# First full version of the audio-tower kernel: patch embedding, eight-head attention with shifted exponentials, and routed expert FFN on hand-placed semaphores

A Trainium2 kernel in raw Bass, reviewed for correctness before it was run.

## The reference

~~~python
import numpy as np
import jax
import jax.numpy as jnp
def _softmax(x, axis=-1):
    return jax.nn.softmax(x, axis=axis)
def _gelu(x):
    return jax.nn.gelu(x, approximate=True)
def _silu(x):
    return jax.nn.silu(x)
def _sigmoid(x):
    return jax.nn.sigmoid(x)
def _layernorm(x, axis=-1, eps=1e-05):
    m = jnp.mean(x, axis=axis, keepdims=True)
    v = jnp.var(x, axis=axis, keepdims=True)
    return (x - m) / jnp.sqrt(v + eps)
def _scatter_add(tgt, idx, src, axis=0):
    return tgt.at[idx].add(src)
def _segment_sum(src, seg, n):
    return jax.ops.segment_sum(src, seg, n)
kernel_name = 'mk_audio_tower_d1_tok_audfeat512_r4_428c8b'
def setup_inputs(seed: int=0):
    np.random.seed(seed)
    _w = jnp.asarray
    def _rec_inputs():
        import jax
        import jax.numpy as jnp
        _rk = jax.random.key(seed)
        x = 7.22013e-05 + 1.00017 * jax.random.normal(jax.random.fold_in(_rk, 1), (16, 512, 128), jnp.float32)
        return x
    x = _rec_inputs()
    def _L0_tok_setup():
        import jax, jax.numpy as jnp
        import numpy as np
        PATCH_SIZES = [8, 16, 32]
        STRIDE_RATIO = 0.5
        CTX = 512
        NUM_FEATURES = 128
        D_MODEL = 128
        BATCH = 32
        def _n_patches(p):
            s = max(1, int(p * STRIDE_RATIO))
            return (CTX - p) // s + 1
        def _extract_patches(x, patch_size, stride):
            n = (x.shape[1] - patch_size) // stride + 1
            idx = jnp.arange(n)[:, None] * stride + jnp.arange(patch_size)[None, :]
            w = x[:, idx, :]
            return w.reshape(x.shape[0], n, patch_size * x.shape[2])
        def _forward(x, W0, b0, pos0, W1, b1, pos1, W2, b2, pos2, scale_emb):
            params = [(W0, b0, pos0), (W1, b1, pos1), (W2, b2, pos2)]
            outs = []
            for i, (p, (W, b, pos)) in enumerate(zip(PATCH_SIZES, params)):
                s = max(1, int(p * STRIDE_RATIO))
                pt = _extract_patches(x, p, s)
                y = jnp.einsum('bnk,dk->bnd', pt, W) + b
                n = pt.shape[1]
                y = y + pos[:, :n, :] + scale_emb[i]
                outs.append(y)
            return jnp.concatenate(outs, axis=1)
        key = jax.random.key(seed)
        ks = jax.random.split(key, 12)
        inp = {'x': jax.random.normal(ks[0], (BATCH, CTX, NUM_FEATURES), dtype=jnp.float32)}
        for i, p in enumerate(PATCH_SIZES):
            k_in = p * NUM_FEATURES
            n = _n_patches(p)
            inp[f'W{i}'] = jax.random.normal(ks[1 + 3 * i], (D_MODEL, k_in), dtype=jnp.float32) / np.sqrt(k_in)
            inp[f'b{i}'] = jax.random.normal(ks[2 + 3 * i], (D_MODEL,), dtype=jnp.float32) / np.sqrt(k_in)
            inp[f'pos{i}'] = 0.02 * jax.random.normal(ks[3 + 3 * i], (1, n, D_MODEL), dtype=jnp.float32)
        inp['scale_emb'] = jax.random.normal(ks[10], (len(PATCH_SIZES), D_MODEL), dtype=jnp.float32)
        return inp
    _L0_tok_all = _L0_tok_setup()
    _L0_tok_in = {k: v for k, v in _L0_tok_all.items() if k in ('W0', 'b0', 'pos0', 'W1', 'b1', 'pos1', 'W2', 'b2', 'pos2', 'scale_emb')}
    del _L0_tok_all
    def _L0_attn_setup():
        import jax, jax.numpy as jnp
        import numpy as np
        from math import sqrt
        key = jax.random.key(seed)
        k1, k2, k3, k4 = jax.random.split(key, 4)
        bs, N, D, H = (2, 1024, 128, 8)
        z = jax.random.normal(k1, (bs, N, D), dtype=jnp.float32)
        w_qkv = jax.random.normal(k2, (3 * D, D), dtype=jnp.float32) * (1.0 / sqrt(D))
        w_agg = jax.random.normal(k3, (D, D), dtype=jnp.float32) * (1.0 / sqrt(D))
        b_agg = jax.random.normal(k4, (D,), dtype=jnp.float32) * 0.01
        return {'z': z, 'w_qkv': w_qkv, 'w_agg': w_agg, 'b_agg': b_agg}
    _L0_attn_all = _L0_attn_setup()
    _L0_attn_in = {k: v for k, v in _L0_attn_all.items() if k in ('w_qkv', 'w_agg', 'b_agg')}
    del _L0_attn_all
    def _L0_ffn_setup():
        import jax, jax.numpy as jnp
        import numpy as np
        NUM_EXPERTS = 8
        TOP_K = 2
        key = jax.random.key(seed)
        k0, k1, k2, k3, k4 = jax.random.split(key, 5)
        sl, bs, hs, ffn = (512, 2, 128, 512)
        T = sl * bs
        x = jax.random.normal(k0, (sl, bs, hs), jnp.float32)
        expert_weights = jax.random.uniform(k1, (T, TOP_K), jnp.float32)
        expert_indices = jax.random.randint(k2, (T, TOP_K), 0, NUM_EXPERTS)
        w1 = jax.random.normal(k3, (NUM_EXPERTS, hs, ffn), jnp.float32) * hs ** (-0.5)
        w2 = jax.random.normal(k4, (NUM_EXPERTS, ffn, hs), jnp.float32) * ffn ** (-0.5)
        return dict(x=x, expert_weights=expert_weights, expert_indices=expert_indices, w1=w1, w2=w2)
    _L0_ffn_all = _L0_ffn_setup()
    _L0_ffn_in = {k: v for k, v in _L0_ffn_all.items() if k in ('expert_weights', 'expert_indices', 'w1', 'w2')}
    del _L0_ffn_all
    return {'x': x, 'L0_tok_W0': _L0_tok_in['W0'], 'L0_tok_b0': _L0_tok_in['b0'], 'L0_tok_pos0': _L0_tok_in['pos0'], 'L0_tok_W1': _L0_tok_in['W1'], 'L0_tok_b1': _L0_tok_in['b1'], 'L0_tok_pos1': _L0_tok_in['pos1'], 'L0_tok_W2': _L0_tok_in['W2'], 'L0_tok_b2': _L0_tok_in['b2'], 'L0_tok_pos2': _L0_tok_in['pos2'], 'L0_tok_scale_emb': _L0_tok_in['scale_emb'], 'L0_attn_w_qkv': _L0_attn_in['w_qkv'], 'L0_attn_w_agg': _L0_attn_in['w_agg'], 'L0_attn_b_agg': _L0_attn_in['b_agg'], 'L0_ffn_expert_weights': _L0_ffn_in['expert_weights'], 'L0_ffn_expert_indices': _L0_ffn_in['expert_indices'], 'L0_ffn_w1': _L0_ffn_in['w1'], 'L0_ffn_w2': _L0_ffn_in['w2']}
def reference(x, L0_tok_W0, L0_tok_b0, L0_tok_pos0, L0_tok_W1, L0_tok_b1, L0_tok_pos1, L0_tok_W2, L0_tok_b2, L0_tok_pos2, L0_tok_scale_emb, L0_attn_w_qkv, L0_attn_w_agg, L0_attn_b_agg, L0_ffn_expert_weights, L0_ffn_expert_indices, L0_ffn_w1, L0_ffn_w2):
    import jax
    import jax.numpy as jnp
    def _L0_tok_ref(x, W0, b0, pos0, W1, b1, pos1, W2, b2, pos2, scale_emb):
        import jax, jax.numpy as jnp
        import numpy as np
        PATCH_SIZES = [8, 16, 32]
        STRIDE_RATIO = 0.5
        CTX = 512
        NUM_FEATURES = 128
        D_MODEL = 128
        BATCH = 32
        def _n_patches(p):
            s = max(1, int(p * STRIDE_RATIO))
            return (CTX - p) // s + 1
        def _extract_patches(x, patch_size, stride):
            n = (x.shape[1] - patch_size) // stride + 1
            idx = jnp.arange(n)[:, None] * stride + jnp.arange(patch_size)[None, :]
            w = x[:, idx, :]
            return w.reshape(x.shape[0], n, patch_size * x.shape[2])
        def _forward(x, W0, b0, pos0, W1, b1, pos1, W2, b2, pos2, scale_emb):
            params = [(W0, b0, pos0), (W1, b1, pos1), (W2, b2, pos2)]
            outs = []
            for i, (p, (W, b, pos)) in enumerate(zip(PATCH_SIZES, params)):
                s = max(1, int(p * STRIDE_RATIO))
                pt = _extract_patches(x, p, s)
                y = jnp.einsum('bnk,dk->bnd', pt, W) + b
                n = pt.shape[1]
                y = y + pos[:, :n, :] + scale_emb[i]
                outs.append(y)
            return jnp.concatenate(outs, axis=1)
        return _forward(x, W0, b0, pos0, W1, b1, pos1, W2, b2, pos2, scale_emb)
    def _L0_attn_ref(z, w_qkv, w_agg, b_agg):
        import jax, jax.numpy as jnp
        import numpy as np
        from math import sqrt
        bs, N, D = z.shape
        H = 8
        Dh = D // H
        qkv = jnp.einsum('bnd,ed->bne', z, w_qkv).reshape(bs, N, 3, H, Dh)
        q, k, v = jnp.moveaxis(qkv, 2, 0)
        q = q.transpose(0, 2, 1, 3)
        k = k.transpose(0, 2, 1, 3)
        v = v.transpose(0, 2, 1, 3)
        scores = jnp.einsum('bhnd,bhmd->bhnm', q, k) / sqrt(Dh)
        attn = jax.nn.softmax(scores, axis=-1)
        sa = jnp.einsum('bhnm,bhmd->bhnd', attn, v)
        sa = sa.transpose(0, 2, 1, 3).reshape(bs, N, H * Dh)
        out = jnp.einsum('bnd,ed->bne', sa, w_agg) + b_agg
        return out
    def _L0_ffn_ref(x, expert_weights, expert_indices, w1, w2):
        import jax, jax.numpy as jnp
        import numpy as np
        NUM_EXPERTS = 8
        TOP_K = 2
        in_shape = x.shape
        hs = in_shape[-1]
        x_flat = x.reshape(-1, hs)
        T = x_flat.shape[0]
        flat_ids = expert_indices.reshape(-1)
        order = jnp.argsort(flat_ids)
        bin_ids = flat_ids[order]
        token_ids = order // TOP_K
        xg = x_flat[token_ids]
        y = jnp.zeros_like(xg)
        for e in range(NUM_EXPERTS):
            h = jax.nn.gelu(xg @ w1[e], approximate=False)
            y = jnp.where((bin_ids == e)[:, None], h @ w2[e], y)
        w = expert_weights.reshape(-1)[order][:, None]
        out = jnp.zeros((T, hs), x.dtype).at[token_ids].add(w * y)
        return out.reshape(in_shape)
    h = _L0_tok_ref(x, L0_tok_W0, L0_tok_b0, L0_tok_pos0, L0_tok_W1, L0_tok_b1, L0_tok_pos1, L0_tok_W2, L0_tok_b2, L0_tok_pos2, L0_tok_scale_emb)
    h = h + _L0_attn_ref(_layernorm(h, axis=-1), L0_attn_w_qkv, L0_attn_w_agg, L0_attn_b_agg)
    h = h + _L0_ffn_ref(_layernorm(h, axis=-1), L0_ffn_expert_weights, L0_ffn_expert_indices, L0_ffn_w1, L0_ffn_w2)
    return h
_drawn_inputs = setup_inputs
def setup_inputs(seed=0):
    import zlib
    import numpy as np
    out = dict(_drawn_inputs(seed))
    spreads = {}
    factors = {'L0_tok_b0': 3.687,
     'L0_tok_pos0': 6.07,
     'L0_tok_b1': 5.791,
     'L0_tok_pos1': 8.0,
     'L0_tok_b2': 8.0,
     'L0_tok_pos2': 8.0,
     'L0_attn_b_agg': 8.0}
    for name, (base, spread) in spreads.items():
        noise = np.random.default_rng([zlib.crc32(name.encode()), seed]).standard_normal(out[name].shape)
        drawn = base * np.exp(spread * noise) if base else spread * noise
        out[name] = jnp.asarray(drawn.astype(out[name].dtype))
    for name, factor in factors.items():
        out[name] = (out[name] * factor).astype(out[name].dtype)
    return out
~~~

## The kernel

A first version; none has passed the check yet.

The kernel computes the whole layer on one core with raw engine programs. Patch embedding runs as tap-wise matmuls for groups of four batches. Attention is software-pipelined so that stage 1 of batch b+1 overlaps stage 2 of batch b, with scores formed from hi/lo float32r operands and the row maximum folded in as an extra contraction row. Tokens are ranked per expert, then scattered into 128-row slots, passed through a double-buffered expert loop, gathered back and combined.

~~~python
from contextlib import ExitStack
import concourse.bass as bass
from concourse import mybir
F32 = mybir.dt.float32
F32R = mybir.dt.float32r
I32 = mybir.dt.int32
U32 = mybir.dt.uint32
ALU = mybir.AluOpType
ACT = mybir.ActivationFunctionType
AX_X = mybir.AxisListType.X
P = 128
BATCH, CTX = 16, 512
PATCHES = (8, 16, 32)
N_SCALE = tuple((CTX - p) // (p // 2) + 1 for p in PATCHES)
N_AT = (0, N_SCALE[0], N_SCALE[0] + N_SCALE[1])
N = sum(N_SCALE)
N0, N1 = P, N - P
NE = N + 1
TAPS = sum(PATCHES)
TAP_AT = (0, PATCHES[0], PATCHES[0] + PATCHES[1])
R4 = 4
GROUP = 4
HEADS, DH = 8, 16
HALF = HEADS // 2
EPS = 1e-5
T_FFN, TOP_K, EXPERTS, FFN = 1024, 2, 8, 512
TJ = T_FFN // P
COLS = TJ * TOP_K
FC = FFN // P
N_TILES = T_FFN * TOP_K // P + EXPERTS - 1
TILE_N = (N0, N1)
C_IDENT, C_SEL, C_TRI, C_ONES, C_IOTA, C_THR, C_LT, C_TILE, C_KONE, C_END = (
    0, P, P + 16 * P, P + 17 * P, P + 18 * P, P + 19 * P, P + 20 * P, P + 20 * P + 64,
    P + 20 * P + 64 + N_TILES * EXPERTS, P + 20 * P + 64 + N_TILES * EXPERTS + 1)
MAX_ROW = 48
def build(nc, x, wt, pos, bias, wqkv, wagg, bagg, consts, ew, ei, w1, w2, out):
    with ExitStack() as ctx:
        def sb(name, shape, dt=F32):
            return ctx.enter_context(nc.sbuf_tensor(name, shape, dt))
        def sem(name):
            return ctx.enter_context(nc.semaphore(name))
        x_sb = sb("x_sb", [P, BATCH, R4, CTX // R4])
        wt_sb = sb("wt_sb", [P, TAPS, P])
        pos_sb = sb("pos_sb", [P, N])
        bias_sb = sb("bias_sb", [P, 6])
        comb = sb("comb", [P, N])
        wqkv_sb = sb("wqkv_sb", [P, 3 * P])
        wagg_sb = sb("wagg_sb", [P, P])
        bagg_sb = sb("bagg_sb", [P, P])
        c_sb = sb("c_sb", [P, C_END])
        sel_r = sb("sel_r", [P, 4, 4, P], F32R)
        ident_r = sb("ident_r", [P, P], F32R)
        hT = sb("hT", [P, GROUP, N])
        h_sb = sb("h_sb", [P, 2, P])
        hb = sb("hb", [P, 2, 2, P])
        stats = sb("stats", [P, 2, 6])
        mv = sb("mv", [P, 2, 2])
        var_eps = sb("var_eps", [P, 2])
        rstd = sb("rstd", [P, 2])
        eps_t = sb("eps_t", [P, TJ])
        mhalf_t = sb("mhalf_t", [P, TJ])
        z_sb = sb("z_sb", [P, 2, P])
        zT = sb("zT", [P, N])
        qk_hi = sb("qk_hi", [P, 2, NE], F32R)
        qk_lo = sb("qk_lo", [P, 2, NE], F32R)
        v_aug = sb("v_aug", [P, 2, 2, HEADS, 32])
        q_st = sb("q_st", [P, HALF, NE], F32R)
        k_st = sb("k_st", [P, HALF, NE], F32R)
        nmax = sb("nmax", [P, 2, HALF, P], F32R)
        probs = sb("probs", [P, 2, 2, 2, 2, NE])
        o_raw = sb("o_raw", [P, 2, N])
        rden = sb("rden", [P, 2, HEADS])
        o_sb = sb("o_sb", [P, 2, P])
        o_T = sb("o_T", [P, N])
        h1 = sb("h1", [P, 2, 2, P])
        w1_sb = sb("w1_sb", [P, EXPERTS, FFN])
        w2_sb = sb("w2_sb", [P, EXPERTS, FC, P])
        ew_sb = sb("ew_sb", [P, TJ, TOP_K])
        ei_sb = sb("ei_sb", [P, TJ, TOP_K], I32)
        ei_f = sb("ei_f", [P, COLS])
        onehot = sb("onehot", [P, COLS, EXPERTS])
        before = sb("before", [P, COLS + 1, EXPERTS])
        rank = sb("rank", [P, COLS, EXPERTS])
        cmp_t = sb("cmp_t", [P, EXPERTS, 16])
        tiles_e = sb("tiles_e", [P, EXPERTS])
        lt_t = sb("lt_t", [P, EXPERTS, EXPERTS])
        base_e = sb("base_e", [P, EXPERTS])
        end_e = sb("end_e", [P, EXPERTS])
        base_s = sb("base_s", [P, EXPERTS])
        slot_f = sb("slot_f", [P, COLS])
        slot_u = sb("slot_u", [P, COLS], U32)
        te_t = sb("te_t", [P, N_TILES, EXPERTS])
        te_f = sb("te_f", [P, N_TILES])
        te_i = sb("te_i", [P, N_TILES], I32)
        zero = sb("zero", [P, P])
        h1m = sb("h1m", [P, TJ, P])
        stats2 = sb("stats2", [P, TJ, 6])
        mv2 = sb("mv2", [P, TJ, 2])
        var_eps2 = sb("var_eps2", [P, TJ])
        rstd2 = sb("rstd2", [P, TJ])
        z2 = sb("z2", [P, TJ, P])
        zs = sb("zs", [P, 2, P])
        zsT = sb("zsT", [P, 2, P])
        hid = sb("hid", [P, 2, FFN])
        hidT = sb("hidT", [P, 2, FC, P])
        y_sb = sb("y_sb", [P, 2, P])
        g_sb = sb("g_sb", [P, COLS, P])
        tok_ps = ctx.enter_context(nc.psum_tensor("tok_ps", [P, 2, 512], F32))
        s_ps = ctx.enter_context(nc.psum_tensor("s_ps", [P, 4, 512], F32))
        m_ps = ctx.enter_context(nc.psum_tensor("m_ps", [P, 2, 512], F32))
        z_dram = nc.dram_tensor("z_slots", (N_TILES * P, P), F32, kind="Internal").ap()
        y_dram = nc.dram_tensor("y_slots", (N_TILES * P, P), F32, kind="Internal").ap()
        ident = c_sb[:, C_IDENT:C_IDENT + P]
        out_rows = out.rearrange("b n d -> (b n) d")
        consts_in, small_in, idx_in = sem("consts_in"), sem("small_in"), sem("idx_in")
        x_in = [sem(f"x_in{g}") for g in range(BATCH // GROUP)]
        wt_in = [sem(f"wt_in{s}") for s in range(3)]
        w1_in, w2_in = sem("w1_in"), sem("w2_in")
        zero_set, z_cleared = sem("zero_set"), sem("z_cleared")
        pads_set, psum_set = sem("pads_set"), sem("psum_set")
        consts_r = sem("consts_r")
        comb_step, comb_ready = sem("comb_step"), sem("comb_ready")
        tok_done, hT_ready = sem("tok_done"), sem("hT_ready")
        h_turned, h_ready = sem("h_turned"), sem("h_ready")
        stats_ready, mv_ready = sem("stats_ready"), sem("mv_ready")
        eps_added, rstd_ready, hb_ready = sem("eps_added"), sem("rstd_ready"), sem("hb_ready")
        z_ready, z_turned, zT_ready = sem("z_ready"), sem("z_turned"), sem("zT_ready")
        qk_done, v_done = sem("qk_done"), sem("v_done")
        hi_ready, lo_ready, v_ready = sem("hi_ready"), sem("lo_ready"), sem("v_ready")
        stacked, q_st_ready, k_st_ready = sem("stacked"), sem("q_st_ready"), sem("k_st_ready")
        s1_done, max_ready = sem("s1_done"), sem("max_ready")
        max_placed, q_shifted = sem("max_placed"), sem("q_shifted")
        s2_done, probs_ready = sem("s2_done"), sem("probs_ready")
        pv_done, o_raw_ready, o_turned = sem("pv_done"), sem("o_raw_ready"), sem("o_turned")
        rden_ready, o_ready, on_turned, oT_ready = (
            sem("rden_ready"), sem("o_ready"), sem("on_turned"), sem("oT_ready"))
        agg_done, h1_ready = sem("agg_done"), sem("h1_ready")
        stored, h1_free = sem("stored"), sem("h1_free")
        route = sem("route")
        onehot_ready, counted = sem("onehot_ready"), sem("counted")
        routed = sem("routed")
        h1m_in, stats2_ready, mv2_ready = sem("h1m_in"), sem("stats2_ready"), sem("mv2_ready")
        eps2_added, rstd2_ready, z2_ready = sem("eps2_added"), sem("rstd2_ready"), sem("z2_ready")
        scattered = sem("scattered")
        zs_in = [sem("zs_in0"), sem("zs_in1")]
        zs_turned, zsT_ready = sem("zs_turned"), sem("zsT_ready")
        hid_done, hid_ready = sem("hid_done"), sem("hid_ready")
        hid_turned, hidT_ready = sem("hid_turned"), sem("hidT_ready")
        y_done, y_ready = sem("y_done"), sem("y_ready")
        y_out = [sem("y_out0"), sem("y_out1")]
        gathered = sem("gathered")
        combine = sem("combine")
        final_out = sem("final_out")
        block = ctx.enter_context(nc.Block())
        @block.sync
        def _(sp):
            def load_x(g):
                gs = slice(GROUP * g, GROUP * (g + 1))
                sp.dma_start(x_sb[:, gs], x[:, gs]).then_inc(x_in[g], 16)
            def load_wt(s):
                ts = slice(TAP_AT[s], TAP_AT[s] + PATCHES[s])
                sp.dma_start(wt_sb[:, ts], wt[:, ts]).then_inc(wt_in[s], 16)
            load_wt(0)
            load_x(0)
            sp.dma_start(c_sb[:], consts).then_inc(consts_in, 16)
            load_wt(1)
            load_wt(2)
            for dst, src in ((pos_sb, pos), (bias_sb, bias), (wqkv_sb, wqkv), (wagg_sb, wagg), (bagg_sb, bagg)):
                sp.dma_start(dst[:], src).then_inc(small_in, 16)
            sp.dma_start(ei_sb[:], ei.rearrange("(j p) k -> p j k", p=P)).then_inc(idx_in, 16)
            sp.dma_start(ew_sb[:], ew.rearrange("(j p) k -> p j k", p=P)).then_inc(idx_in, 16)
            load_x(1)
            load_x(2)
            load_x(3)
            sp.dma_start(w1_sb[:], w1.rearrange("e h f -> h e f")).then_inc(w1_in, 16)
            sp.dma_start(w2_sb[:], w2.rearrange("e (c p) d -> p e c d", p=P)).then_inc(w2_in, 16)
            sp.wait_ge(zero_set, 1)
            sp.dma_start(z_dram.rearrange("(i p) d -> p i d", p=P),
                         zero[:].unsqueeze(1).to_broadcast([P, N_TILES, P])).then_inc(z_cleared, 16)
            def store_h1(b, par):
                sp.wait_ge(h1_ready, b + 1)
                sp.dma_start(out[bass.ds(b, 1), 0:N0, :].squeeze(0) if not isinstance(b, int) else out[b, 0:N0, :],
                             h1[:, par, 0, :]).then_inc(stored, 16)
                sp.dma_start(out[bass.ds(b, 1), N0:N, :].squeeze(0) if not isinstance(b, int) else out[b, N0:N, :],
                             h1[0:N1, par, 1, :]).then_inc(stored, 16)
                sp.wait_ge(stored, b * 32 + 32)
                sp.sem_inc(h1_free, 1)
            with sp.Fori(0, BATCH // 2) as i:
                for par in range(2):
                    store_h1(i * 2 + par, par)
            sp.dma_start(h1m[:], out_rows[0:T_FFN].rearrange("(j p) d -> p j d", p=P)).then_inc(h1m_in, 16)
            sp.wait_ge(scattered, 16 * COLS)
            def load_zs(i, par):
                sp.dma_start(zs[:, par, :], z_dram[bass.ds(i * P, P), :]).then_inc(zs_in[par], 16)
            def store_y(i, par):
                sp.wait_ge(y_ready, i + 1)
                sp.dma_start(y_dram[bass.ds(i * P, P), :], y_sb[:, par, :]).then_inc(y_out[par], 16)
            load_zs(0, 0)
            load_zs(1, 1)
            def step(i, par, more):
                if more:
                    sp.wait_ge(zs_turned, i + 1)
                    load_zs(i + 2, par)
                store_y(i, par)
            with sp.Fori(0, (N_TILES - 3) // 2) as k:
                for par in range(2):
                    step(k * 2 + par, par, True)
            step(N_TILES - 3, (N_TILES - 3) % 2, True)
            step(N_TILES - 2, (N_TILES - 2) % 2, False)
            step(N_TILES - 1, (N_TILES - 1) % 2, False)
            sp.wait_ge(combine, COLS)
            sp.dma_start(out_rows[0:T_FFN].rearrange("(j p) d -> p j d", p=P), h1m[:]).then_inc(final_out, 16)
            sp.wait_ge(final_out, 16)
        @block.gpsimd
        def _(pool):
            g = nc.gpsimd
            g.memset(zero[:], 0.0).then_inc(zero_set, 1)
            pool.sem_inc(h1_free, 2)
            g.memset(eps_t[:], EPS)
            g.memset(mhalf_t[:], -0.5)
            g.memset(qk_hi[:, :, N:NE].bitcast(F32), 0.0)
            g.memset(qk_lo[:, :, N:NE].bitcast(F32), 0.0)
            g.memset(nmax[:].bitcast(F32), 0.0)
            g.memset(v_aug[:], 0.0).then_inc(pads_set, 1)
            pool.wait_ge(pads_set, 1)
            g.memset(v_aug[:, :, :, :, DH:DH + 1], 1.0).then_inc(pads_set, 1)
            def stage1(b, par):
                pool.wait_ge(mv_ready, b * 2 + 2)
                g.tensor_tensor(var_eps[:], mv[:, :, 1], eps_t[:, 0:2], ALU.add).then_inc(eps_added, 1)
                pool.wait_ge(eps_added, b + 1)
                g.tensor_tensor(rstd[:], var_eps[:], mhalf_t[:, 0:2], ALU.pow).then_inc(rstd_ready, 1)
                pool.wait_ge(h_ready, b + 1)
                g.tensor_tensor(hb[:, par], h_sb[:], bagg_sb[:].unsqueeze(1).to_broadcast([P, 2, P]),
                                ALU.add).then_inc(hb_ready, 1)
            pool.wait_ge(small_in, 16 * 5)
            with pool.Fori(0, BATCH // 2) as i:
                for par in range(2):
                    stage1(i * 2 + par, par)
            pool.wait_ge(mv2_ready, TJ)
            g.tensor_tensor(var_eps2[:], mv2[:, :, 1], eps_t[:], ALU.add).then_inc(eps2_added, 1)
            pool.wait_ge(eps2_added, 1)
            g.tensor_tensor(rstd2[:], var_eps2[:], mhalf_t[:], ALU.pow).then_inc(rstd2_ready, 1)
            pool.wait_ge(routed, 1)
            pool.wait_ge(z_cleared, 16)
            for j in range(TJ):
                pool.wait_ge(z2_ready, j + 1)
                for k in range(TOP_K):
                    c = j * TOP_K + k
                    g.indirect_dma_start(
                        z_dram, bass.IndirectOffsetOnAxis(ap=slot_u[:, c:c + 1], axis=0),
                        z2[:, j, :], None).then_inc(scattered, 16)
            for par in range(2):
                pool.wait_ge(y_out[par], 16 * ((N_TILES + 1 - par) // 2))
            for c in range(COLS):
                g.indirect_dma_start(
                    g_sb[:, c, :], None, y_dram,
                    bass.IndirectOffsetOnAxis(ap=slot_u[:, c:c + 1], axis=0)).then_inc(gathered, 16)
        @block.scalar
        def _(act):
            s = nc.scalar
            def stage1_head(b):
                act.wait_ge(h_turned, b + 1)
                s.copy(h_sb[:], m_ps[:, 0, 0:2 * P].rearrange("p (t d) -> p t d", t=2)).then_inc(h_ready, 1)
            def stage1_zT(b):
                act.wait_ge(z_turned, b + 1)
                s.copy(zT[:], m_ps[:, 1, 0:N]).then_inc(zT_ready, 1)
            def stage1_hi(b):
                act.wait_ge(qk_done, b + 1)
                s.copy(qk_hi[:, :, 0:N], m_ps[:, 0, 0:2 * N].rearrange("p (w n) -> p w n", w=2)).then_inc(hi_ready, 1)
            def stage1_v(b, par):
                act.wait_ge(v_done, b + 1)
                s.copy(v_aug[:, par, :, :, 0:DH],
                       m_ps[:, 1, 0:2 * P].rearrange("p (t h d) -> p t h d", t=2, h=HEADS)).then_inc(v_ready, 1)
            def stage1_stack(b):
                act.wait_ge(stacked, b * 2 + 1)
                s.copy(q_st[:].rearrange("p (a j) n -> p a (j n)", a=2), s_ps[:, 0:2, 0:2 * NE]).then_inc(q_st_ready, 1)
                act.wait_ge(stacked, b * 2 + 2)
                s.activation(k_st[:].rearrange("p (a j) n -> p a (j n)", a=2), s_ps[:, 2:4, 0:2 * NE],
                             ACT.Identity, bias=c_sb[:, C_KONE:C_KONE + 1]).then_inc(k_st_ready, 1)
            def exps(b, t):
                for f in range(2):
                    act.wait_ge(s2_done, b * 4 + (2 * t + f + 1))
                    n = TILE_N[t]
                    s.activation(probs[0:n, t, f].rearrange("p r j n -> p r (j n)"),
                                 s_ps[0:n, 2 * f:2 * f + 2, 0:2 * NE], ACT.Exp,
                                 scale=DH ** -0.5).then_inc(probs_ready, 1)
            def stage2_oraw(b):
                act.wait_ge(pv_done, b + 1)
                s.copy(o_raw[:], m_ps[:, 0, 0:2 * N].rearrange("p (r n) -> p r n", r=2)).then_inc(o_raw_ready, 1)
            def stage2_oT(b):
                act.wait_ge(on_turned, b + 1)
                s.copy(o_T[:], m_ps[:, 0, 0:N]).then_inc(oT_ready, 1)
            def stage1(b, par):
                stage1_head(b)
                stage1_zT(b)
                stage1_hi(b)
                stage1_v(b, par)
                stage1_stack(b)
            def slot(b, par):
                stage1_head(b + 1)
                stage1_zT(b + 1)
                exps(b, 0)
                stage1_hi(b + 1)
                exps(b, 1)
                stage1_v(b + 1, 1 - par)
                stage2_oraw(b)
                stage1_stack(b + 1)
                stage2_oT(b)
            act.wait_ge(pads_set, 2)
            act.wait_ge(consts_in, 16)
            stage1(0, 0)
            with act.Fori(0, BATCH // GROUP - 1) as g:
                for j in range(GROUP):
                    slot(g * GROUP + j, j % 2)
            for b in range(BATCH - GROUP, BATCH - 1):
                slot(b, b % 2)
            exps(BATCH - 1, 0)
            exps(BATCH - 1, 1)
            stage2_oraw(BATCH - 1)
            stage2_oT(BATCH - 1)
            def gelu(i, par):
                act.wait_ge(hid_done, i + 1)
                s.activation(hid[:, par, :], s_ps[:, par, :], ACT.Gelu).then_inc(hid_ready, 1)
            with act.Fori(0, N_TILES // 2) as k:
                for par in range(2):
                    gelu(k * 2 + par, par)
            gelu(N_TILES - 1, (N_TILES - 1) % 2)
        @block.vector
        def _(dve):
            v = nc.vector
            v.memset(m_ps[:], 0.0).then_inc(psum_set, 1)
            dve.wait_ge(consts_in, 16)
            v.tensor_copy(ident_r[:], ident).then_inc(consts_r, 1)
            v.tensor_copy(sel_r[:].rearrange("p a j m -> p (a j m)"),
                          c_sb[:, C_SEL:C_SEL + 16 * P]).then_inc(consts_r, 1)
            dve.wait_ge(small_in, 16 * 5)
            for i in range(3):
                v.tensor_scalar(comb[:, N_AT[i]:N_AT[i] + N_SCALE[i]], pos_sb[:, N_AT[i]:N_AT[i] + N_SCALE[i]],
                                bias_sb[:, i:i + 1], bias_sb[:, 3 + i:4 + i], ALU.add, ALU.add).then_inc(comb_ready, 1)
            dve.wait_ge(comb_ready, 3)
            steps = [0]
            def link(ins):
                steps[0] += 1
                ins.then_inc(route, 1)
                dve.wait_ge(route, steps[0])
            dve.wait_ge(idx_in, 32)
            link(v.tensor_copy(ei_f[:], ei_sb[:].rearrange("p j k -> p (j k)")))
            v.tensor_tensor(onehot[:], ei_f[:].unsqueeze(2).to_broadcast([P, COLS, EXPERTS]),
                            c_sb[:, C_IOTA:C_IOTA + P].rearrange("p (c e) -> p c e", e=EXPERTS),
                            ALU.is_equal).then_inc(onehot_ready, 1)
            link(v.memset(before[:, 0, :], 0.0))
            dve.wait_ge(counted, 2)
            for c in range(COLS):
                link(v.tensor_tensor(before[:, c + 1, :], before[:, c, :],
                                     s_ps[:, 1, c * EXPERTS:(c + 1) * EXPERTS], ALU.add))
            total = before[:, COLS, :]
            link(v.tensor_tensor(cmp_t[:], total.unsqueeze(2).to_broadcast([P, EXPERTS, 16]),
                                 c_sb[:, C_THR:C_THR + P].rearrange("p (e m) -> p e m", m=16), ALU.is_gt))
            link(v.tensor_reduce(tiles_e[:], cmp_t[:], AX_X, ALU.add))
            link(v.tensor_tensor(lt_t[:], tiles_e[:].unsqueeze(1).to_broadcast([P, EXPERTS, EXPERTS]),
                                 c_sb[:, C_LT:C_LT + 64].rearrange("p (e f) -> p e f", f=EXPERTS), ALU.mult))
            link(v.tensor_reduce(base_e[:], lt_t[:], AX_X, ALU.add))
            link(v.tensor_tensor(end_e[:], base_e[:], tiles_e[:], ALU.add))
            link(v.tensor_scalar(base_s[:], base_e[:], float(P), None, ALU.mult))
            link(v.tensor_tensor(rank[:], before[:, 0:COLS, :],
                                 s_ps[:, 0, 0:P].rearrange("p (c e) -> p c e", e=EXPERTS), ALU.add))
            link(v.tensor_tensor(rank[:], rank[:], base_s[:].unsqueeze(1).to_broadcast([P, COLS, EXPERTS]), ALU.add))
            link(v.tensor_tensor(rank[:], rank[:], onehot[:], ALU.mult))
            link(v.tensor_reduce(slot_f[:], rank[:], AX_X, ALU.add))
            link(v.tensor_copy(slot_u[:], slot_f[:]))
            link(v.tensor_tensor(te_t[:], end_e[:].unsqueeze(1).to_broadcast([P, N_TILES, EXPERTS]),
                                 c_sb[:, C_TILE:C_TILE + N_TILES * EXPERTS].rearrange("p (i e) -> p i e", e=EXPERTS),
                                 ALU.is_le))
            link(v.tensor_reduce(te_f[:], te_t[:], AX_X, ALU.add))
            v.tensor_scalar(te_i[:], te_f[:], float(EXPERTS - 1), None, ALU.min).then_inc(routed, 1)
            def hT_evac(g):
                dve.wait_ge(tok_done, g * 3 + 3)
                for i, src in enumerate((tok_ps[:, 0, 0:GROUP * N_SCALE[0]],
                                         tok_ps[:, 1, 0:GROUP * N_SCALE[1]],
                                         tok_ps[:, 1, GROUP * N_SCALE[1]:GROUP * (N_SCALE[1] + N_SCALE[2])])):
                    a, n = N_AT[i], N_SCALE[i]
                    v.tensor_tensor(hT[:, :, a:a + n], src.rearrange("p (b n) -> p b n", b=GROUP),
                                    comb[:, a:a + n].unsqueeze(1).to_broadcast([P, GROUP, n]),
                                    ALU.add).then_inc(hT_ready, 1)
            def stage1_stats(b):
                dve.wait_ge(h_ready, b + 1)
                for t in range(2):
                    v.bn_stats(stats[:, t, :], h_sb[:, t, :]).then_inc(stats_ready, 1)
                dve.wait_ge(stats_ready, b * 2 + 2)
                dve.wait_ge(consts_in, 16)
                for t in range(2):
                    v.bn_aggr(mv[:, t, :], stats[:, t, :]).then_inc(mv_ready, 1)
            def stage1_z(b):
                dve.wait_ge(rstd_ready, b + 1)
                for t in range(2):
                    v.tensor_scalar(z_sb[:, t, :], h_sb[:, t, :], mv[:, t, 0:1], rstd[:, t:t + 1],
                                    ALU.subtract, ALU.mult).then_inc(z_ready, 1)
            def stage1_lo(b):
                dve.wait_ge(hi_ready, b + 1)
                v.tensor_tensor(qk_lo[:, :, 0:N], m_ps[:, 0, 0:2 * N].rearrange("p (w n) -> p w n", w=2),
                                qk_hi[:, :, 0:N].bitcast(F32), ALU.subtract).then_inc(lo_ready, 1)
            def stage1_max(b, t):
                n = TILE_N[t]
                for f in range(2):
                    dve.wait_ge(s1_done, b * 4 + (2 * t + f + 1))
                    dst = nmax[0:n, t, 2 * f:2 * f + 2, :].rearrange("p j (r m) -> p r j m", r=2)[:, :, :, MAX_ROW]
                    src = s_ps[0:n, 2 * f:2 * f + 2, 0:2 * NE].rearrange("p r (j n) -> p r j n", j=2)[:, :, :, 0:N]
                    v.tensor_reduce(dst, src, AX_X, ALU.max, negate=True).then_inc(max_ready, 1)
            def stage2_shift(b):
                dve.wait_ge(max_placed, b + 1)
                qv = q_st[:].rearrange("p (a j) n -> p a (j n)", a=2)
                v.tensor_tensor(qv, s_ps[:, 0:2, 0:2 * NE], qv.bitcast(F32), ALU.add).then_inc(q_shifted, 1)
            def stage2_norm(b):
                dve.wait_ge(o_turned, b + 1)
                for t in range(2):
                    n = TILE_N[t]
                    o = m_ps[0:n, 1, 256 * t:256 * (t + 1)].rearrange("p (h e) -> p h e", e=32)
                    v.reciprocal(rden[0:n, t, :], o[:, :, DH]).then_inc(rden_ready, 1)
                dve.wait_ge(rden_ready, b * 2 + 2)
                for t in range(2):
                    n = TILE_N[t]
                    o = m_ps[0:n, 1, 256 * t:256 * (t + 1)].rearrange("p (h e) -> p h e", e=32)
                    v.tensor_tensor(o_sb[0:n, t, :].rearrange("p (h d) -> p h d", d=DH), o[:, :, 0:DH],
                                    rden[0:n, t, :].unsqueeze(2).to_broadcast([n, HEADS, DH]),
                                    ALU.mult).then_inc(o_ready, 1)
            def stage2_h1(b, par):
                dve.wait_ge(agg_done, b + 1)
                dve.wait_ge(hb_ready, b + 1)
                dve.wait_ge(h1_free, b + 1)
                v.tensor_tensor(h1[:, par], m_ps[:, 1, 0:2 * P].rearrange("p (t d) -> p t d", t=2),
                                hb[:, par], ALU.add).then_inc(h1_ready, 1)
            def stage1(b):
                stage1_stats(b)
                stage1_z(b)
                stage1_lo(b)
                stage1_max(b, 0)
                stage1_max(b, 1)
            def slot(b, par, j, g=None):
                if j == GROUP - 1 and g is not None:
                    hT_evac(g + 1)
                stage1_stats(b + 1)
                stage2_shift(b)
                stage1_z(b + 1)
                stage1_lo(b + 1)
                stage2_norm(b)
                stage1_max(b + 1, 0)
                stage1_max(b + 1, 1)
                stage2_h1(b, par)
            hT_evac(0)
            stage1(0)
            with dve.Fori(0, BATCH // GROUP - 1) as g:
                for j in range(GROUP):
                    slot(g * GROUP + j, j % 2, j, g)
            for b in range(BATCH - GROUP, BATCH - 1):
                slot(b, b % 2, 0)
            stage2_shift(BATCH - 1)
            stage2_norm(BATCH - 1)
            stage2_h1(BATCH - 1, 1)
            dve.wait_ge(h1m_in, 16)
            for j in range(TJ):
                v.bn_stats(stats2[:, j, :], h1m[:, j, :]).then_inc(stats2_ready, 1)
            for j in range(TJ):
                dve.wait_ge(stats2_ready, j + 1)
                v.bn_aggr(mv2[:, j, :], stats2[:, j, :]).then_inc(mv2_ready, 1)
            dve.wait_ge(rstd2_ready, 1)
            for j in range(TJ):
                v.tensor_scalar(z2[:, j, :], h1m[:, j, :], mv2[:, j, 0:1], rstd2[:, j:j + 1],
                                ALU.subtract, ALU.mult).then_inc(z2_ready, 1)
            def zsT_evac(i, par):
                dve.wait_ge(zs_turned, i + 1)
                v.tensor_copy(zsT[:, par, :], m_ps[:, 0, 0:P]).then_inc(zsT_ready, 1)
            def hidT_evac(i, par):
                dve.wait_ge(hid_turned, i + 1)
                v.tensor_copy(hidT[:, par].rearrange("p c s -> p (c s)"), s_ps[:, 2 + par, :]).then_inc(hidT_ready, 1)
            def y_evac(i, par, old=True):
                dve.wait_ge(y_done, i + 1)
                if old:
                    dve.wait_ge(y_out[par], (i - par) * 8)
                v.tensor_copy(y_sb[:, par, :], m_ps[:, 1, 0:P]).then_inc(y_ready, 1)
            def step(i, par, more_z, more_h, old=True):
                if more_z:
                    zsT_evac(i + 2, par)
                y_evac(i, par, old)
                if more_h:
                    hidT_evac(i + 1, 1 - par)
            zsT_evac(0, 0)
            zsT_evac(1, 1)
            hidT_evac(0, 0)
            step(0, 0, True, True, False)
            step(1, 1, True, True, False)
            with dve.Fori(1, (N_TILES - 3) // 2) as k:
                for par in range(2):
                    step(k * 2 + par, par, True, True)
            step(N_TILES - 3, (N_TILES - 3) % 2, True, True)
            step(N_TILES - 2, (N_TILES - 2) % 2, False, True)
            step(N_TILES - 1, (N_TILES - 1) % 2, False, False)
            dve.wait_ge(gathered, 16 * COLS)
            for k in range(TOP_K):
                if k:
                    dve.wait_ge(combine, TJ)
                for j in range(TJ):
                    v.scalar_tensor_tensor(out=h1m[:, j, :], in0=g_sb[:, j * TOP_K + k, :],
                                           scalar=ew_sb[:, j, k:k + 1], in1=h1m[:, j, :],
                                           op0=ALU.mult, op1=ALU.add).then_inc(combine, 1)
        @block.tensor
        def _(pe):
            def tok(g, lo, hi):
                for c in range(lo, hi):
                    i = 0 if c < TAP_AT[1] else 1 if c < TAP_AT[2] else 2
                    t = c - TAP_AT[i]
                    st = PATCHES[i] // 2 // R4
                    q0, n = t // R4, N_SCALE[i]
                    xs = x_sb[:, bass.ds(g * GROUP, GROUP), t % R4, q0:q0 + (n - 1) * st + 1:st]
                    o0 = 0 if i < 2 else GROUP * N_SCALE[1]
                    dst = tok_ps[:, min(i, 1), o0:o0 + GROUP * n].rearrange("p (b n) -> p b n", b=GROUP)
                    mm = pe.matmul(dst, wt_sb[:, c, :], xs, start=(t == 0), stop=(t == PATCHES[i] - 1))
                    if t == PATCHES[i] - 1:
                        mm.then_inc(tok_done, 1)
            def h_turn(b, j, g=None):
                if g is not None:
                    pe.wait_ge(hT_ready, g * 3 + 3)
                pe.transpose(m_ps[:, 0, 0:P], hT[:, j, 0:N0], ident)
                pe.transpose(m_ps[0:N1, 0, P:2 * P], hT[:, j, N0:N], ident).then_inc(h_turned, 1)
            def z_turn(b):
                pe.wait_ge(z_ready, b * 2 + 2)
                pe.transpose(m_ps[:, 1, 0:N0], z_sb[:, 0, :], ident)
                pe.transpose(m_ps[:, 1, N0:N], z_sb[0:N1, 1, :], ident[0:N1, 0:N1]).then_inc(z_turned, 1)
            def project(b):
                pe.wait_ge(zT_ready, b + 1)
                for w in range(2):
                    mm = pe.matmul(m_ps[:, 0, w * N:(w + 1) * N], wqkv_sb[:, w * P:(w + 1) * P], zT[:],
                                   start=True, stop=True)
                mm.then_inc(qk_done, 1)
                pe.matmul(m_ps[:, 1, 0:P], zT[:, 0:N0], wqkv_sb[:, 2 * P:3 * P], start=True, stop=True)
                pe.matmul(m_ps[0:N1, 1, P:2 * P], zT[:, N0:N], wqkv_sb[:, 2 * P:3 * P],
                          start=True, stop=True).then_inc(v_done, 1)
            def stack(b):
                pe.wait_ge(lo_ready, b + 1)
                for w in range(2):
                    for j in range(HALF):
                        dst = s_ps[:, 2 * w + j // 2, (j % 2) * NE:(j % 2 + 1) * NE]
                        pe.matmul(dst, sel_r[:, 2 * w, j, :], qk_hi[:, w, :], start=True, stop=False)
                        mm = pe.matmul(dst, sel_r[:, 2 * w + 1, j, :], qk_lo[:, w, :], start=False, stop=True)
                    mm.then_inc(stacked, 1)
            def scores(a, bb, t, f, done):
                n = TILE_N[t]
                for jj in range(2):
                    for r in range(2):
                        j = 2 * f + jj
                        mm = pe.matmul(s_ps[0:n, 2 * f + r, jj * NE:(jj + 1) * NE],
                                       a[64 * r:64 * r + 64, j, P * t:P * t + n], bb[64 * r:64 * r + 64, j, :],
                                       start=True, stop=True)
                mm.then_inc(done, 1)
            def s1(b, t):
                for f in range(2):
                    if t == 0 and f == 0:
                        pe.wait_ge(q_st_ready, b + 1)
                        pe.wait_ge(k_st_ready, b + 1)
                    if t == 1:
                        pe.wait_ge(max_ready, b * 4 + f + 1)
                    scores(q_st, k_st, t, f, s1_done)
            def place_max(b):
                pe.wait_ge(max_ready, b * 4 + 4)
                for j in range(HALF):
                    for t in range(2):
                        n = TILE_N[t]
                        w = P if t == 0 else NE - P
                        o = (j % 2) * NE + P * t
                        mm = pe.matmul(s_ps[:, j // 2, o:o + w], nmax[0:n, t, j, :], ident_r[0:n, 0:w],
                                       start=True, stop=True)
                mm.then_inc(max_placed, 1)
            def s2(b, t):
                for f in range(2):
                    if t == 0 and f == 0:
                        pe.wait_ge(q_shifted, b + 1)
                    if t == 1:
                        pe.wait_ge(probs_ready, b * 4 + f + 1)
                    scores(k_st, q_st, t, f, s2_done)
            def pv(b, par):
                pe.wait_ge(probs_ready, b * 4 + 4)
                for r in range(2):
                    for t in range(2):
                        n = TILE_N[t]
                        for j in range(HALF):
                            mm = pe.matmul(m_ps[32 * j:32 * j + 32, 0, r * N:(r + 1) * N],
                                           v_aug[0:n, par, t, HALF * r + j, :],
                                           probs[0:n, t, j // 2, r, j % 2, 0:N],
                                           start=(t == 0), stop=(t == 1))
                mm.then_inc(pv_done, 1)
            def o_turn(b):
                pe.wait_ge(o_raw_ready, b + 1)
                for t in range(2):
                    n = TILE_N[t]
                    for r in range(2):
                        mm = pe.transpose(m_ps[0:n, 1, 256 * t + P * r:256 * t + P * (r + 1)],
                                          o_raw[:, r, P * t:P * t + n], ident)
                mm.then_inc(o_turned, 1)
            def on_turn(b):
                pe.wait_ge(o_ready, b * 2 + 2)
                pe.transpose(m_ps[:, 0, 0:N0], o_sb[:, 0, :], ident)
                pe.transpose(m_ps[:, 0, N0:N], o_sb[0:N1, 1, :], ident[0:N1, 0:N1]).then_inc(on_turned, 1)
            def aggregate(b):
                pe.wait_ge(oT_ready, b + 1)
                pe.matmul(m_ps[:, 1, 0:P], o_T[:, 0:N0], wagg_sb[:], start=True, stop=True)
                pe.matmul(m_ps[0:N1, 1, P:2 * P], o_T[:, N0:N], wagg_sb[:], start=True,
                          stop=True).then_inc(agg_done, 1)
            pe.wait_ge(x_in[0], 16)
            pe.wait_ge(wt_in[0], 16)
            tok(0, 0, TAP_AT[1])
            pe.wait_ge(consts_in, 16)
            pe.wait_ge(onehot_ready, 1)
            oh = onehot[:].rearrange("p c e -> p (c e)")
            pe.matmul(s_ps[:, 0, 0:P], c_sb[:, C_TRI:C_TRI + P], oh, start=True, stop=True).then_inc(counted, 1)
            pe.matmul(s_ps[:, 1, 0:P], c_sb[:, C_ONES:C_ONES + P], oh, start=True, stop=True).then_inc(counted, 1)
            pe.wait_ge(wt_in[1], 16)
            tok(0, TAP_AT[1], TAP_AT[2])
            pe.wait_ge(wt_in[2], 16)
            tok(0, TAP_AT[2], TAPS)
            pe.wait_ge(psum_set, 1)
            h_turn(0, 0, 0)
            z_turn(0)
            pe.wait_ge(small_in, 16 * 5)
            project(0)
            pe.wait_ge(consts_r, 2)
            pe.wait_ge(routed, 1)
            stack(0)
            s1(0, 0)
            s1(0, 1)
            for q in x_in[1:]:
                pe.wait_ge(q, 16)
            SHARE = (0, 16, 32, 48, TAPS)
            def slot(b, par, j, g=None):
                chunks = list(range(SHARE[j], SHARE[j + 1])) if g is not None else []
                k = [0]
                def fill(n):
                    if chunks:
                        lo = chunks[0] + k[0]
                        hi = min(lo + n, chunks[-1] + 1)
                        if hi > lo:
                            tok(g + 1, lo, hi)
                            k[0] += hi - lo
                m = len(chunks)
                nxt = (j + 1) % GROUP
                if j == GROUP - 1:
                    fill(m)
                h_turn(b + 1, nxt, g + 1 if (j == GROUP - 1 and g is not None) else None)
                fill(m // 8)
                place_max(b)
                fill(m // 4)
                z_turn(b + 1)
                s2(b, 0)
                project(b + 1)
                fill(m // 8)
                s2(b, 1)
                fill(m // 4)
                pv(b, par)
                stack(b + 1)
                o_turn(b)
                fill(m // 8)
                s1(b + 1, 0)
                on_turn(b)
                fill(m)
                s1(b + 1, 1)
                aggregate(b)
            with pe.Fori(0, BATCH // GROUP - 1) as g:
                for j in range(GROUP):
                    slot(g * GROUP + j, j % 2, j, g)
            for j in range(GROUP - 1):
                slot(BATCH - GROUP + j, j % 2, j)
            b = BATCH - 1
            place_max(b)
            s2(b, 0)
            s2(b, 1)
            pv(b, 1)
            o_turn(b)
            on_turn(b)
            aggregate(b)
            def zs_turn(i, par, n_in):
                pe.wait_ge(zs_in[par], n_in)
                pe.transpose(m_ps[:, 0, 0:P], zs[:, par, :], ident).then_inc(zs_turned, 1)
            def hidden(i, par):
                e = pe.value_load(te_i[0:1, bass.ds(i, 1)], min_val=0, max_val=EXPERTS - 1)
                pe.wait_ge(zsT_ready, i + 1)
                pe.matmul(s_ps[:, par, :], zsT[:, par, :], w1_sb[:, bass.ds(e, 1), :].rearrange("p a f -> p (a f)"),
                          start=True, stop=True).then_inc(hid_done, 1)
            def hid_turn(i, par):
                pe.wait_ge(hid_ready, i + 1)
                for c in range(FC):
                    mm = pe.transpose(s_ps[:, 2 + par, c * P:(c + 1) * P], hid[:, par, c * P:(c + 1) * P], ident)
                mm.then_inc(hid_turned, 1)
            def down(i, par):
                e = pe.value_load(te_i[0:1, bass.ds(i, 1)], min_val=0, max_val=EXPERTS - 1)
                pe.wait_ge(hidT_ready, i + 1)
                for c in range(FC):
                    mm = pe.matmul(m_ps[:, 1, 0:P], hidT[:, par, c, :],
                                   w2_sb[:, bass.ds(e, 1), c, :].rearrange("p a d -> p (a d)"),
                                   start=(c == 0), stop=(c == FC - 1))
                mm.then_inc(y_done, 1)
            def step(i, par, more_z, more_h, prev=True):
                if more_z:
                    zs_turn(i + 2, par, (i - par) * 8 + 32)
                if prev:
                    pe.wait_ge(y_ready, i)
                down(i, par)
                if more_h:
                    hid_turn(i + 1, 1 - par)
                if more_z:
                    hidden(i + 2, par)
            pe.wait_ge(w1_in, 16)
            pe.wait_ge(w2_in, 16)
            pe.wait_ge(h1_ready, BATCH)
            zs_turn(0, 0, 16)
            hidden(0, 0)
            zs_turn(1, 1, 16)
            hid_turn(0, 0)
            hidden(1, 1)
            with pe.Fori(0, (N_TILES - 3) // 2) as k:
                for par in range(2):
                    step(k * 2 + par, par, True, True)
            step(N_TILES - 3, (N_TILES - 3) % 2, True, True)
            step(N_TILES - 2, (N_TILES - 2) % 2, False, True)
            step(N_TILES - 1, (N_TILES - 1) % 2, False, False)
def constants(np):
    c = np.zeros((P, C_END), np.float32)
    c[:, C_IDENT:C_IDENT + P] = np.eye(P)
    sel = np.zeros((P, 4, HALF, P), np.float32)
    for r in range(2):
        for j in range(HALF):
            for d in range(DH):
                src = (HALF * r + j) * DH + d
                row = 64 * r + d
                for which, blocks in enumerate(((0, 1), (2,), (0, 2), (1,))):
                    for blk in blocks:
                        sel[src, which, j, row + DH * blk] = 1.0
    c[:, C_SEL:C_SEL + 16 * P] = sel.reshape(P, -1)
    c[:, C_TRI:C_TRI + P] = np.triu(np.ones((P, P)), 1)
    c[:, C_ONES:C_ONES + P] = 1.0
    c[:, C_IOTA:C_IOTA + P] = np.tile(np.arange(EXPERTS), COLS)
    c[:, C_THR:C_THR + P] = np.tile(np.arange(16) * P, EXPERTS)
    c[:, C_LT:C_LT + 64] = np.tril(np.ones((EXPERTS, EXPERTS)), -1).reshape(-1)
    c[:, C_TILE:C_TILE + N_TILES * EXPERTS] = np.repeat(np.arange(N_TILES), EXPERTS)
    c[MAX_ROW, C_KONE] = c[64 + MAX_ROW, C_KONE] = 1.0
    return c
def kernel(**inputs):
    import numpy as np
    import concourse.bacc as bacc
    from concourse.bass_utils import run_bass_kernel_spmd
    a = {k: np.asarray(v) for k, v in inputs.items()}
    arrays = {
        "x": a["x"].transpose(2, 0, 1).reshape(P, BATCH, CTX // R4, R4).transpose(0, 1, 3, 2),
        "wt": np.concatenate([a[f"L0_tok_W{i}"].reshape(P, p, P).transpose(2, 1, 0)
                              for i, p in enumerate(PATCHES)], axis=1),
        "pos": np.concatenate([a[f"L0_tok_pos{i}"][0] for i in range(3)], axis=0).T,
        "bias": np.stack([a[f"L0_tok_b{i}"] for i in range(3)]
                         + [a["L0_tok_scale_emb"][i] for i in range(3)], axis=1),
        "wqkv": a["L0_attn_w_qkv"].T,
        "wagg": a["L0_attn_w_agg"].T,
        "bagg": np.broadcast_to(a["L0_attn_b_agg"][None, :], (P, P)),
        "consts": constants(np),
        "ew": a["L0_ffn_expert_weights"],
        "ei": a["L0_ffn_expert_indices"],
        "w1": a["L0_ffn_w1"],
        "w2": a["L0_ffn_w2"],
    }
    arrays = {k: np.ascontiguousarray(v) for k, v in arrays.items()}
    nc = bacc.Bacc("TRN2", target_bir_lowering=False, num_devices=1)
    aps = [nc.dram_tensor(k, v.shape, mybir.dt.from_np(v.dtype), kind="ExternalInput").ap() for k, v in arrays.items()]
    out = nc.dram_tensor("out", (BATCH, N, P), F32, kind="ExternalOutput").ap()
    build(nc, *aps, out)
    r = run_bass_kernel_spmd(nc, [arrays], core_ids=[0])
    return r.results[0]["out"]
~~~

## The check

The check is the build for the chip, then a run in the instruction-level simulator with its race detector on. The run must end, and the outputs must be finite and agree with the reference within bounds. The ways it can end:

A. it passes
B. a data race: two accesses to the same memory (SBUF, PSUM or DRAM) that nothing orders, a PSUM bank conflict among them
C. a semaphore race: a wait that different increments can meet, or an increment or clear that is not ordered with a wait and can change what the wait sees
D. deadlock or hang: instructions wait on each other for ever, whether the build finds the cycle, the simulator stops, or the run times out
E. NaN or inf turns up in an output or on the way
F. wrong values: finite, but they differ from the reference by more than the check allows
G. a read of memory that was never written or still holds another tile's data, or an access out of bounds
H. the build refuses the kernel: no space, an operand or instruction that the hardware rules do not allow, or a check of the builder such as low-precision accumulation
I. the chip stops the program with an error

## The review, before the run

**Space.** N is 221 and NE is 222. SBUF comes to about 198 KB per partition against roughly 208 KiB usable. `tok_ps`, `s_ps` and `m_ps` use 2+4+2 banks, exactly all eight. Semaphores number under a hundred.

**Bank 0 of `m_ps`.** In slot b it carries, in order:
- the h transposes of b+1;
- q/k of b+1;
- the `pv` output of b;
- the o transposes of b.

The q/k values have two readers. ACT reads them in `stage1_hi(b + 1)`. DVE reads them in `stage1_lo(b + 1)`, through `m_ps[:, 0, 0:2 * N]`. The next writer is `pv(b)`, into `m_ps[32 * j:32 * j + 32, 0, r * N:(r + 1) * N]`.

Its only wait is `pe.wait_ge(probs_ready, b * 4 + 4)`. That count comes from ACT, which runs `stage1_hi(b + 1)` before `exps(b, 1)`, so the ACT read is covered. The DVE read is not, because no exponential waits on `lo_ready`. The PE's only wait on it is in `stack(b + 1)`, and the slot calls `pv(b, par)` before `stack(b + 1)`. `q_shifted` and `z_ready` precede `stage1_lo` in DVE order and prove nothing about it.

In time the subtraction probably ends during the two exponentials, but no semaphore says so. The Trainium skill's PSUM page treats a TensorE write beside a VectorE read in one bank and quadrant as a collision, so this is more than a formality.

**`h_sb`, single-buffered.** Its readers are DVE (`bn_stats`, `stage1_z`) and Pool (`hb[:, par]` from `h_sb`). ACT rewrites it in `stage1_head(b + 1)` after `h_turned`.
- DVE's reads of b are covered through `z_ready` and PE order.
- Pool issues the `hb` add after `rstd_ready`, and `hb_ready` is waited on only in `stage2_h1(b)`, at the end of slot b. The rewrite comes at the start of slot b.

Several microseconds of attention separate the two, but no edge does. This is a second unordered pair.

**Other reuse, closed:**
- `m_ps` bank 1: `z_turn(b + 1)` follows `stage2_h1(b - 1)` through DVE order and `z_ready`. `o_turn` follows the v copy through ACT order and `o_raw_ready`.
- `s_ps`: `place_max` waits for four maxima, `s2` for `q_shifted` or `probs_ready`, and `s1` for both stacked copies. `stack(b + 1)` follows `pv`'s probability wait.
- `hT` and `tok_ps`: `hT_evac(g + 1)` waits on `tok_done`, which follows the last old transpose on PE. The next `tok` follows the `hT_ready` wait.
- `v_aug` alternates on `par`. `hb` and `h1` reuse is covered by DVE order and `h1_free`.
- FFN: `zsT`, `hid`, `hidT` and the banks are each protected by PE order or an earlier wait in the PE sequence, and `y_sb` by DVE's wait on `y_out`.

**Counts.**
- `tok_done` and `hT_ready` rise 3 per group, `max_ready` and `probs_ready` 4 per batch, and `stored` 32 per batch.
- `y_out` ends at 192 and 176 for 12 and 11 tiles, as Pool expects.
- `zs_in` has one load in flight per semaphore.
- `h1_free` starts at 2 from Pool, and SP cannot add before DVE passes its first wait.
- A walk through one slot and the first three FFN steps finds no cycle.

**Layout and numerics.**
- The strided taps reach at most column 127 of `x_sb`.
- The sel blocks give hi·hi, hi·lo and lo·hi. Row 48 is zero in q until the shift and one in k.
- The rounded maximum cancels in the normalisation.
- Accumulation groups sharing a bank and quadrant finish before the next `start`.
- Stale rows 93–127 are finite after the `m_ps` memset and are never stored.
- Ranks, tile bases, the 23-tile bound and the combine agree with the reference.

**Build doubts.** Three forms cannot be confirmed from the text: Pool `ALU.pow` on two tensors, float32r operands padded through `bitcast(F32)` memsets, and a matmul output starting at partition 96. The sixteen scatters into `z_dram` are also in flight together, though their rows are distinct.

The least trusted place is `pv(b)` overwriting bank 0 without waiting on `lo_ready`, with the `h_sb` rewrite next.

A 6%, B 76%, C 2%, D 2%, E 1%, F 2%, G 2%, H 8%, I 1%.

Forecast: B

## The result

The version failed with a data race.

~~~text
RaceCondition: Single-core race (core 0)
WRITE(h_sb) without proper synchronization with prior op READ(h_sb) which is Pool instruction #16, but this WRITE is only synchronized with Pool instructions through #15.
Prior Instruction I-211 :  PL TensorTensor wait:S[h_ready]>=R[Pool_tmp_206] out=[dt.float32@hb_set:[[512, 128], [1, 256]]] in=[dt.float32@h_sb_set:[[256, 128], [1, 256]], dt.float32@bagg_sb_set:[[128, 128], [0, 2], [1, 128]]] op=AluOpType.add  update:S[hb_ready]++1
Current Instruction I-364 : ACT TensorCopy wait:S[h_turned]>=R[Activation_tmp_361] out=[dt.float32@h_sb_set:[[256, 128], [1, 256]]] in=[dt.float32@m_ps_set:[[1024, 128], [1, 256]]]  update:S[h_ready]++1
~~~

## The repair

A later version passed the same check. Against the failing version:

~~~diff
--- before.py
+++ after.py
@@ -258,7 +258,9 @@
         @block.scalar
         def _(act):
             s = nc.scalar
-            def stage1_head(b):
+            def stage1_head(b, first=False):
+                if not first:
+                    act.wait_ge(hb_ready, b)
                 act.wait_ge(h_turned, b + 1)
                 s.copy(h_sb[:], m_ps[:, 0, 0:2 * P].rearrange("p (t d) -> p t d", t=2)).then_inc(h_ready, 1)
             def stage1_zT(b):
@@ -291,7 +293,7 @@
                 act.wait_ge(on_turned, b + 1)
                 s.copy(o_T[:], m_ps[:, 0, 0:N]).then_inc(oT_ready, 1)
             def stage1(b, par):
-                stage1_head(b)
+                stage1_head(b, True)
                 stage1_zT(b)
                 stage1_hi(b)
                 stage1_v(b, par)
@@ -576,8 +578,10 @@
                     if t == 1:
                         pe.wait_ge(probs_ready, b * 4 + f + 1)
                     scores(k_st, q_st, t, f, s2_done)
-            def pv(b, par):
+            def pv(b, par, last=False):
                 pe.wait_ge(probs_ready, b * 4 + 4)
+                if not last:
+                    pe.wait_ge(lo_ready, b + 2)
                 for r in range(2):
                     for t in range(2):
                         n = TILE_N[t]
@@ -671,7 +675,7 @@
             place_max(b)
             s2(b, 0)
             s2(b, 1)
-            pv(b, 1)
+            pv(b, 1, last=True)
             o_turn(b)
             on_turn(b)
             aggregate(b)
~~~

## Which parts matter

Each of these was run through the same check:

- only the part of the repair at lines 261 to 261 (from `def stage1_head(b):`) of the failing version: failed with a data race ("PsumBankConflict: PSUM bank conflict (core 0): PE WRITE(m_ps) and the earlier DVE READ(m_ps) both use PSUM bank 6, partitions 0-31, and nothing orders them: the earlier instruction is DVE instruction #61 and engine PE is only synchronized with DVE instructions through #60. Two engines may not access one 2048-byte PSUM bank within the same 32-partition quadrant at the same time, reads included and whether or not their bytes overlap (here partitions 0-127 on DVE and 0-31 on PE): the bank is one single-ported RAM per partition and the hardware does not arbi")
- only the part of the repair at lines 579 to 581 (from `def pv(b, par):`) of the failing version: failed with a data race, as before
- the repair without its part at lines 294 to 294 (from `stage1_head(b)`) of the failing version: passed the check
- the repair without its part at lines 674 to 674 (from `pv(b, 1)`) of the failing version: deadlocked ("DeadlockException: Deadlock detected! / simulate(): machine quiescent with 48 timeline(s) still parked — deadlock: /   core 0 I-1060: parked on SemWait { wait: SyncWait { sync_type: semaphore, id: 147, ant_name: Some("o_turned"), wait_mode: sem_ge_imm, wait_value: Some(16), wait_reg: None }, receive_overhead_ns: 7 }")

## Why

`h_sb` has one copy and is read by two engines. In `stage1` on Pool, `g.tensor_tensor(hb[:, par], h_sb[:], bagg_sb[:]...)` reads it and increments `hb_ready`. On ACT, `stage1_head(b + 1)` rewrites it with `s.copy(h_sb[:], m_ps[:, 0, 0:2 * P]...)`. In the failing version the only wait in `stage1_head` is `act.wait_ge(h_turned, b + 1)`, with the next batch as its argument.

Follow what `h_turned` proves about Pool. PE issues `h_turn(b + 1)` after `z_turn(b)`, which waited on `z_ready`. DVE makes z after `dve.wait_ge(rstd_ready, b + 1)`, and Pool's pow sets `rstd_ready`. So the chain reaches the pow of batch b.

The `hb` add is the Pool instruction after the pow in the code. Its own signal, `hb_ready`, is awaited only by DVE in `stage2_h1(b)`. That call ends slot b, while ACT rewrites `h_sb` at the start of slot b. The message says the same: the read is Pool #16, and the write is synchronized through #15.

The operands and the `hb_ready` update identify the read as the `hb` add. The register in the write's wait puts it inside ACT's `Fori`. The batch is left open.

The repair adds `act.wait_ge(hb_ready, b)` to `stage1_head`. Called for batch b+1 it waits for b+1 increments, so the adds of batches 0 to b are complete. This is a real edge from the reader's completion to the writer, and it cures the race.

That part alone then failed on a second fault. `pv(b)` writes `m_ps[32 * j:32 * j + 32, 0, ...]` and its own only wait is on `probs_ready`. DVE's `stage1_lo(b + 1)` reads q/k from the same bank, and PE waits for that batch's `lo_ready` only later, in `stack(b + 1)`.

The second message fits this pair. `tok_ps` and `s_ps` take six banks, so bank 6 is `m_ps[:, 0]`. Partitions 0-31 on PE match the j=0 output of `pv`, and 0-127 on DVE match `stage1_lo`. Counting DVE calls from 1 puts #61 on `stage1_lo(1)` in slot 0. The same count for Pool does not put #16 on an `hb` add, so the identification rests on bank and partitions.

`pe.wait_ge(lo_ready, b + 2)` supplies the missing edge: b+2 increments cover the subtraction of batch b+1. With this part alone the run failed as before, so both waits are needed.

The parameter `last` belongs to that wait. `stage1_lo` runs 16 times, but b = 15 would demand 17.

Without `pv(b, 1, last=True)` the run deadlocked:
- On PE, `pv(15)` comes before `o_turn(15)`, which would bring `o_turned` to 16. PE stops in `pv` on a 17th `lo_ready` that nothing produces.
- On DVE, `stage2_norm(15)` waits for `o_turned` ≥ 16, the wait printed, so it waits for PE.

`stage1_head(b, True)` is not needed. For b = 0 the wait is `hb_ready` ≥ 0, which always holds, and the repair without that line passed.

The evidence does not show whether the Pool add or the DVE subtraction is ever late in time. The messages report a missing order, not a wrong value.

## On a chip

Harm is possible for both pairs, but no run on a chip is shown. By the code, if ACT's copy lands before Pool's add has finished reading, `hb` of batch b can take values of batch b+1 and `h1` is then wrong; the skill's overview, "Trainium Architecture — The Big Picture", calls unsynchronized access to shared memory a real hazard. For `pv` against `stage1_lo`, the Trainium skill's PSUM page reports that overlapping use of one bank and quadrant raises an error and mostly gives the reader wrong data; whether the two overlap in time is not shown.

## The review in hindsight

The forecast was B, and both unordered pairs were named before any run. The deciding step for the reported one was: "`hb_ready` is waited on only in `stage2_h1(b)`, at the end of slot b. The rewrite comes at the start of slot b." That compares the position of the reader's only completion wait with the position of the next write, which is the tool's complaint.

The `pv` step was equally sound. It found that no exponential waits on `lo_ready` and that "the slot calls `pv(b, par)` before `stack(b + 1)`". The run with only the `h_sb` wait failed at that place.

The ranking did not match the order of the report. `pv(b)` was called the least trusted place and the `h_sb` rewrite came second, yet the rewrite was reported first. In slot order `stage1_head(b + 1)` runs well before `pv(b)`, so the code already suggested which pair a checker would meet first.

The timing remarks, "Several microseconds of attention separate the two" and "probably ends during the two exponentials", rest on no measurement. B was still given by far the highest chance.

The build doubts over `ALU.pow`, the bitcast memsets and the output at partition 96 are closed by the passing repair, which keeps all three.

## What to carry to other kernels

For each single-buffered tile or PSUM bank in a software pipeline, list every reader on every engine, and check that the next writer waits on something that follows each reader's own completion. A wait that reaches the instruction just before the read, or a `lo_ready` wait placed after the overwriting matmul, does not cover it. When a new wait looks one batch ahead, count its increments for the last trip: here 16 increments against a demand for 17 deadlocked.
